# A change to a kernel

A Trainium2 kernel in raw Bass. Each change is traced through the code before it is run; then its result is given, and at the end why.

## The inputs

From the reference program:

~~~python
kernel_name = 'mk_seq_postln_d1_jaxref_r4_b77ff8'
~~~

The reference program's inputs, by name, type and shape:

~~~text
L0_attn_x: float32 [4, 1024, 256]
L0_attn_W_in: float32 [256, 1160]
L0_attn_conv_w: float32 [640, 4]
L0_attn_conv_b: float32 [640]
L0_attn_dt_bias: float32 [8]
L0_attn_A_log: float32 [8]
L0_attn_D: float32 [8]
L0_attn_norm_w: float32 [512]
L0_attn_W_out: float32 [512, 256]
L0_ffn_sg: float32 [704, 256]
L0_ffn_su: float32 [704, 256]
L0_ffn_sd: float32 [256, 704]
L0_ffn_rg: float32 [7, 704, 256]
L0_ffn_ru: float32 [7, 704, 256]
L0_ffn_rd: float32 [7, 256, 704]
L0_ffn_wr: float32 [7, 256]
L0_ffn_rb: float32 [7]
~~~

## The kernel

This version passes the check below. Parts that the changes do not touch are left out, as marked.

~~~python
from contextlib import ExitStack
import numpy as np
import concourse.bass as bass
from concourse import mybir
F32 = mybir.dt.float32
F32R = mybir.dt.float32r
U32 = mybir.dt.uint32
I32 = mybir.dt.int32
ALU = mybir.AluOpType
ACT = mybir.ActivationFunctionType
AX_X = mybir.AxisListType.X
P = 128
# ... lines 13 to 23 left out
NC = 4
BLK = NC * Q
NBLK = T // BLK
# ... lines 27 to 37 left out
NTR = (2 * T + NE * (TILE - 1)) // TILE
NTR += NTR % 2
NTS = T // TILE
# ... lines 41 to 43 left out
class Block:
    def __init__(self, b, par):
        self.b, self.par = b, par
    def next(self):
        return Block(self.b, 1) if self.par == 0 else Block(self.b + 1, 0)
    def prev(self):
        return Block(self.b, 0) if self.par else Block(self.b - 1, 1)
    def count(self, per, n):
        return self.b * (2 * per) + (self.par * per + n)
def count(k, per, n):
    v = k.count(per, n + BIAS)
    return max(v, BIAS) if isinstance(v, int) else v
# ... lines 56 to 119 left out
def mixer(nc, x, xT, W_in, conv_w, conv_b, dt_bias, A_log, Dh, norm_w, W_out, wr, rb, consts, xs,
          pos_all, off_y, share_all, base, cst, table, pads):
    with ExitStack() as ctx:
# ... lines 123 to 172 left out
        after = sb("after", [P, Q], F32R)
# ... lines 174 to 184 left out
        S = sb("S", [NST, DI])
# ... lines 186 to 222 left out
        PX, PG, PD0, PD1, PY, PI = [bank(n) for n in ("PX", "PG", "PD0", "PD1", "PY", "PI")]
# ... lines 224 to 234 left out
        s_hold = sem("s_hold")
        (s_XT, s_xt, s_Bt, s_G, s_D, s_am, s_E, s_Gm, s_xd, s_xw, s_M, s_Y, s_yi, s_t1, s_ya, s_S2, s_ds, s_S,
         s_yz, s_ss, s_ms, s_rs, s_YT, s_yT, s_O, s_r, s_bs, s_mv, s_ve, s_r1, s_x1) = [sem("s_" + n) for n in (
             "XT xt Bt G D am E Gm xd xw M Y yi t1 ya S2 ds S yz ss ms rs YT yT O r bs mv ve r1 x1").split()]
        s_RT, s_rT, s_lg, s_lr, s_lm, s_ex, s_mask, s_rk, s_rr, s_pos, s_dvr = [sem(n) for n in (
            "s_RT s_rT s_lg s_lr s_lm s_ex s_mask s_rk s_rr s_pos s_dvr").split()]
        s_sc, s_scd = sem("s_sc"), sem("s_scd")
        s_xo = [sem("s_xo0"), sem("s_xo1")]
        block = ctx.enter_context(nc.Block())
        def loop(eng, body):
            body(Block(0, 0), True, False)
            with eng.Fori(0, NBLK // 2 - 1) as b:
                body(Block(b, 1), False, False)
                body(Block(b + 1, 0), False, False)
            body(Block(NBLK // 2 - 1, 1), False, True)
        def start(eng, *sems):
            for s in sems:
                eng.sem_inc(s, BIAS)
        s_v = sem("s_v")
        s_pads, s_pad, s_zero = sem("s_pads"), sem("s_pad"), sem("s_zero")
        FIRST, LAST, END = Block(0, 0), Block(NBLK // 2 - 1, 1), Block(NBLK // 2, 0)
# ... lines 256 to 258 left out
        def _(sp):
            for s in s_xo:
                sp.sem_inc(s, 16)
            w_v = W_in.rearrange("(a p) n -> p a n", p=P)
            sp.dma_start(w_raw[:, :, X0:], w_v[:, :, X0:]).then_inc(s_w, 16)
            def load_x(f):
                sp.wait_ge(s_xhi, count(f, 1, 0))
                sp.sem_inc(s_hold, 1)
                sp.wait_ge(s_xlo, count(f, 1, 0))
                sp.sem_inc(s_hold, 1)
                t0 = f.b * (2 * BLK) + f.par * BLK
                sp.dma_start(x_raw[:, :, :], xT[:, :, bass.ds(t0, BLK)]).then_inc(s_xT, 16)
            def load_residual(f):
                sp.wait_ge(s_r, count(f, NC, -NC))
                sp.sem_inc(s_hold, 1)
                g0 = f.b * (2 * NC) + f.par * NC
                sp.dma_start(xres[f.par][:, :, :], x_v[:, bass.ds(g0, NC), :]).then_inc(s_xres[f.par], 16)
            def store(k):
                sp.wait_ge(s_x1, count(k, NC, NC))
                sp.sem_inc(s_hold, 1)
# ... lines 279 to 295 left out
            store(LAST)
# ... lines 297 to 307 left out
        def _(pool):
# ... lines 309 to 314 left out
            def decays(q, c):
# ... lines 316 to 326 left out
                for am, half in ((am_hi, a_hi), (am_lo, a_lo)):
                    last = nc.gpsimd.tensor_tensor(
                        am[:, :, :], half[q.par][:, c, :].bitcast(F32).unsqueeze(2).to_broadcast([P, NH, Q]),
# ... lines 330 to 353 left out
            def rms(k, c):
                pool.wait_ge(s_ss, count(k, NC, c + 1))
                pool.wait_ge(s_r, count(k, NC, c - 1))
                pool.sem_inc(s_hold, 1)
# ... lines 358 to 362 left out
            def deviation(k, c):
                pool.wait_ge(s_mv, count(k, NC, c + 1))
                pool.wait_ge(s_x1, count(k, NC, c))
                pool.sem_inc(s_hold, 1)
# ... lines 367 to 374 left out
            def slot_of(k, c, more, rows_of=None):
# ... lines 376 to 387 left out
                if rows_of:
                    if c == NC - 1:
                        pool.wait_ge(s_pos, count(rows_of, 1, 1))
                        pool.sem_inc(s_hold, 1)
# ... lines 392 to 402 left out
            def body(k, first, last):
# ... lines 404 to 406 left out
                if not last:
                    slot_of(k.next(), 0, 2, None if first else k.prev())
                    if not first:
                        pool.wait_ge(s_sc, k.count(16 * 2 * NC, 0))
                        pool.sem_inc(s_scd, 1)
            loop(pool, body)
            deviation(LAST, NC - 1)
            scatter(LAST.prev(), 0, 2)
            scatter(LAST.prev(), 1, 0)
            scatter(LAST.prev(), 1, 2)
            pool.wait_ge(s_pos, count(LAST, 1, 1))
            pool.sem_inc(s_hold, 1)
            for i in range(2):
                scatter(LAST, i, 0)
                scatter(LAST, i, 2)
            pool.wait_ge(s_sc, END.count(16 * 2 * NC, 0))
        @block.scalar
        def _(act):
# ... lines 425 to 496 left out
            def router_rows(k, half):
                act.wait_ge(s_RT, count(k, 2, half + 1))
                act.wait_ge(s_lg, count(k, 1, 0))
                nc.scalar.activation(x1T[:, 2 * half:2 * half + 2, :, :].rearrange("p c a t -> p (c a t)"),
# ... lines 501 to 576 left out
            router_rows(LAST, 0)
            router_rows(LAST, 1)
            router_exp(LAST)
        @block.vector
        def _(dve):
            start(dve, s_xlo, s_halo, s_dtn, s_dt, s_soft, s_tap, s_Gm, s_xd, s_M, s_t1, s_ya, s_S, s_yz, s_r, s_bs,
                  s_mv, s_x1, s_lr, s_lm, s_mask, s_rr, s_pos, s_dvr)
# ... lines 584 to 734 left out
            def residual(k, c):
                if c == 0:
                    dve.wait_ge(s_xres[k.par], landed(k, 1))
                dve.wait_ge(s_x1, count(k, NC, c))
# ... lines 739 to 745 left out
                dve.sem_inc(s_hold, 1)
                V.bn_aggr(mv[:, :], st6[:, :]).then_inc(s_mv, 1)
            def finish(k, c):
# ... lines 749 to 752 left out
                V.tensor_scalar(x1[k.par][:, c, :], r[:, :], mv[:, 0:1], rln[:, :], ALU.subtract,
                                ALU.mult).then_inc(s_x1, 1)
# ... lines 755 to 812 left out
            def ranks(k):
                dve.wait_ge(s_rk, count(k, 1, 1))
                V.tensor_copy(rk[:, :, :, :].rearrange("p i c e -> p (i c e)"),
                              PY[:, 0:2 * NC * NE]).then_inc(s_rr, 1)
            def slots(k):
                dve.wait_ge(s_rr, count(k, 1, 1))
# ... lines 819 to 840 left out
            def tile_table():
                steps = Steps()
                dve.wait_ge(s_pos, count(LAST, 1, 1))
# ... lines 844 to 949 left out
            residual(LAST, NC - 1)
            finish(LAST, NC - 1)
            logits(LAST)
            choices(LAST)
            ranks(LAST)
            slots(LAST)
            shares(LAST)
            tile_table()
        @block.tensor
        def _(pe):
# ... lines 960 to 983 left out
                    last = mm(PF[DT_TOKENS % 2][:, c * NH:(c + 1) * NH], dtT[:, c * Q:(c + 1) * Q],
                              cst[0:NH, C_ID:C_ID + NH], start=True, stop=True)
                last.then_inc(s_pf, 1)
            def channels(f, u):
                pe.wait_ge(s_pff, count(f, PF_USES, CHANNEL_USE[u] - 1))
                product(PF[CHANNEL_USE[u] % 2][:, :], lambda kt: w_of(kt, X0 + CHANNELS[u] * P, P),
                        lambda kt: (x_hi[:, kt, :], x_lo[:, kt, :])).then_inc(s_pf, 1)
            def sums(f):
                pe.wait_ge(s_pff, count(f, PF_USES, SUMS - 1))
                pe.wait_ge(s_dt, count(f, 1, 1))
                al = a[f.par][:, :, :].rearrange("p c h -> p (c h)")
                for i, m in enumerate((C_INCL, C_GTR, C_ONE)):
                    last = mm(PF[SUMS % 2][:, i * NC * NH:(i + 1) * NC * NH], cst[:, m:m + P], al,
                              start=True, stop=True)
                last.then_inc(s_pf, 1)
            def gates(f, c):
                pe.wait_ge(s_pff, count(f, PF_USES, GATES + c - 1))
                product(PF[(GATES + c) % 2][:, :], lambda kt: x_of(kt, c),
                        lambda kt: w_of(kt, Z0, DI)).then_inc(s_pf, 1)
            def x_tokens(q, c):
                cols = slice(c * Q, (c + 1) * Q)
                if c == 0:
                    pe.wait_ge(s_sil, count(q, 3, 3))
                pe.wait_ge(s_yT, count(q, NC, max(c - 1, 0)))
                for m in range(MX):
                    last = nc.tensor.transpose(PX[:, m * P:(m + 1) * P], xch[q.par][:, m, cols], ident)
                last.then_inc(s_XT, 1)
            def scores(q, c):
                cols = slice(c * Q, (c + 1) * Q)
                if c == 0:
                    pe.wait_ge(s_sil, count(q, 3, 2))
                pe.wait_ge(s_Gm, count(q, NC, c))
                pe.wait_ge(s_Bt, count(q, NC, c))
                pe.wait_ge(s_r, count(q, NC, c - 1))
                mm(PG[:, 0:Q], BT[q.par][:, cols], CT[q.par][:, cols], start=True, stop=True)
                nc.tensor.transpose(PG[:, Q:Q + NST], BT[q.par][:, cols],
                                    cst[0:NST, C_ID:C_ID + NST]).then_inc(s_G, 1)
            def decays(q, c):
                pe.wait_ge(s_am, count(q, NC, c + 1))
                pe.wait_ge(s_E, count(q, NC, c))
                for bank, h in ((PD0, 0), (PD1, NH // 2)):
                    for am in (am_hi, am_lo):
                        last = mm(bank[:, :], after[:, :], am[:, h:h + NH // 2, :].rearrange("p h t -> p (h t)"),
                                  start=(am is am_hi), stop=(am is am_lo))
                last.then_inc(s_D, 1)
            def mix(k, c, first):
                cols = slice(c * Q, (c + 1) * Q)
                pe.wait_ge(s_S, count(k, NC, c))
                if c == 0 and first:
                    pe.wait_ge(s_S0, 1)
                mm(PI[:, :], CT[k.par][:, cols], S[:, :], start=True, stop=True).then_inc(s_yi, 1)
                pe.wait_ge(s_ya, count(k, NC, c))
                if c == 2 and not first:
                    pe.wait_ge(s_lr, count(k, 1, 0))
                if c == 0 and not first:
                    pe.wait_ge(s_rr, count(k, 1, -1))
                pe.wait_ge(s_xd, count(k, NC, c + 1))
                pe.wait_ge(s_M, count(k, NC, c + 1))
                for m in range(MX):
                    mm(PY[:, m * P:(m + 1) * P], xch[k.par][:, m, cols], Dd[:, m, :], start=True, stop=False)
                    for h in (2 * m, 2 * m + 1):
                        last = mm(PY[:, h * HD:(h + 1) * HD], M[c % 2][:, h, :],
                                  xdt[c % 2][:, h * HD:(h + 1) * HD], start=False, stop=(h % 2 == 1))
                last.then_inc(s_Y, 1)
                pe.wait_ge(s_Bt, count(k, NC, c + 1))
                pe.wait_ge(s_xw, count(k, NC, c + 1))
                pe.wait_ge(s_t1, count(k, NC, c + 1))
                mm(PI[0:NST, :], B_tok[c % 2][:, :], xw[c % 2][:, :], start=True, stop=True).then_inc(s_ds, 1)
            def turned(k, c):
                pe.wait_ge(s_xt, count(k, NC, min(c + 2, NC)))
                pe.wait_ge(s_yz, count(k, NC, c + 1))
                for m in range(MX):
                    last = nc.tensor.transpose(PX[:, m * P:(m + 1) * P], yz[c % 2][:, m * P:(m + 1) * P], ident)
                last.then_inc(s_YT, 1)
            def project(k, c, more):
                pe.wait_ge(s_yT, count(k, NC, c + 1))
                pe.wait_ge(s_Gm, count(k, NC, c + 1 + more))
                pe.wait_ge(s_Bt, count(k, NC, c + 1 + more))
                pe.wait_ge(s_r, count(k, NC, c))
                for m in range(MX):
# ... lines 1064 to 1070 stand in the diff
                        at = (i * KT + kt) * P
                        last = nc.tensor.transpose(PY[:, at:at + P],
                                                   x1[k.par][:, 2 * half + i, kt * P:(kt + 1) * P], ident)
                last.then_inc(s_RT, 1)
            def logits(k):
                pe.wait_ge(s_rT, count(k, 2, 2))
                for c in range(NC):
                    for kt in range(KT):
                        last = mm(PY[:, c * NE:(c + 1) * NE], x1T[:, c, kt, :], wr_sb[:, kt, :],
                                  start=(kt == 0), stop=(kt == KT - 1))
                last.then_inc(s_lg, 1)
            def ranks(k):
                pe.wait_ge(s_mask, count(k, 1, 1))
                mk = mask[:, :, :].rearrange("p c e -> p (c e)")
                mm(PY[:, 0:NC * NE], cst[:, C_LESS:C_LESS + P], mk, start=True, stop=True)
                mm(PY[:, NC * NE:2 * NC * NE], cst[:, C_ONE:C_ONE + P], mk, start=True, stop=True).then_inc(s_rk, 1)
            dt_rows(FIRST)
            channels(FIRST, 0)
            pe.wait_ge(s_small, 144)
            dt_tokens(FIRST)
            for u in range(1, 5):
                channels(FIRST, u)
            sums(FIRST)
            pe.wait_ge(s_wlo, 2)
            gates(FIRST, 0)
            gates(FIRST, 1)
            pe.wait_ge(s_Dd, MX + 1)
            decays(FIRST, 0)
            scores(FIRST, 0)
            x_tokens(FIRST, 0)
            gates(FIRST, 2)
            gates(FIRST, 3)
            pe.wait_ge(s_wo, MX)
            def body(k, first, last):
                f = k.next()
                for c in range(NC):
                    q, n = following(k, c)
                    more = 0 if last and n == 0 else 1
                    if c == 3 and more:
                        decays(q, n)
                    mix(k, c, first)
                    if c == 3:
                        if more:
                            scores(q, n)
                            gates(f, 3)
                        turned(k, c)
                        if not first:
                            pe.wait_ge(s_ya, count(k, NC, NC))
                            ranks(k.prev())
                        if more:
                            x_tokens(q, n)
                        project(k, c, more)
                        continue
                    x_tokens(q, n)
                    scores(q, n)
                    decays(q, n)
                    if c == 0:
                        if not last:
                            dt_rows(f)
                            channels(f, 0)
                            dt_tokens(f)
                        turned(k, c)
                        if not last:
                            channels(f, 1)
                            channels(f, 2)
                    if c == 1:
                        if not first:
                            pe.wait_ge(s_ya, count(k, NC, 2))
                            router_rows(k.prev(), 0)
                        if not last:
                            channels(f, 3)
                        if not first:
                            router_rows(k.prev(), 1)
                        turned(k, c)
                        if not last:
                            channels(f, 4)
                        if not first:
                            logits(k.prev())
                    if c == 2:
                        if not last:
                            sums(f)
                            gates(f, 0)
                        turned(k, c)
                        if not last:
                            gates(f, 1)
                            gates(f, 2)
# ... lines 1157 to 1162 stand in the diff
            ranks(LAST)
ROUTED, SHARED, NONE = "routed", "shared", None
PARTS = [(0, GU), (GU, 2 * GU), (2 * GU, WROW)]
def moe(nc, experts, xs, ys, out, pos_all, off_y, share_all, cst, table):
    with ExitStack() as ctx:
        def sb(name, shape, dt=F32):
            return ctx.enter_context(nc.sbuf_tensor(name, shape, dt))
        def bank(name):
            return ctx.enter_context(nc.psum_tensor(name, [P, 512], F32))
        def sem(name):
            return ctx.enter_context(nc.semaphore(name))
        def pair(name, shape, dt=F32):
            return [sb(f"{name}{i}", shape, dt) for i in range(2)]
        w_raw = sb("we_raw", [P, WROW])
        w_hi = pair("we_hi", [P, WROW], F32R)
        w_lo = pair("we_lo", [P, WROW], F32R)
        rows = pair("rows", [P, 2, DM])
        xt_hi = pair("xt_hi", [P, KT, TILE], F32R)
        xt_lo = pair("xt_lo", [P, KT, TILE], F32R)
        gate = pair("gate", [P, TILE])
        h = pair("h", [P, TILE])
        h_hi = pair("h_hi", [P, NCH, TILE], F32R)
        h_lo = pair("h_lo", [P, NCH - 1, TILE], F32R)
        y_sb = pair("y_sb", [P, 2, DM])
        x1r = pair("x1r", [P, 2, DM])
        got = pair("got", [P, 2, 2, DM])
        idx = pair("idx", [P, 4], U32)
        share = pair("share", [P, 4])
        o = pair("o", [P, 2, DM])
        st6 = sb("mst6", [P, 2, 6])
        mv = sb("mmv", [P, 2, 2])
        rstd = sb("mrstd", [P, 2])
        mhalf = sb("mmhalf", [P, 2])
        pos_y = sb("pos_y", [P, 2 * T // P], U32)
        by = sb("by", [P, 2 * T // P])
        inreg = sb("inreg", [P, 2 * T // P])
        hop = sb("hop", [P, 1])
        H = [bank(f"H{i}") for i in range(NCH)]
        PT, PY = bank("PT"), bank("PYo")
        s_part = [sem(f"s_part{i}") for i in range(3)]
        s_rows = [sem("s_rows0"), sem("s_rows1")]
        s_x1r = [sem("s_x1r0"), sem("s_x1r1")]
        s_got = [sem("s_got0"), sem("s_got1")]
        s_ys = [sem("s_ys0"), sem("s_ys1")]
        s_out = [sem("s_out0"), sem("s_out1")]
        (s_wh, s_wl, s_wlp, s_xh, s_xl, s_T, s_gu, s_dn, s_sg, s_h, s_hh, s_hl, s_y, s_yr, s_idx, s_shr,
         s_o, s_mvr, s_rstd, s_mh, s_c, s_pc, s_hold) = [sem("m_" + n) for n in (
             "wh wl wlp xh xl T gu dn sg h hh hl y yr idx shr o mvr rstd mh c pc hold").split()]
        s_v, s_posy = sem("m_v"), sem("m_posy")
        block = ctx.enter_context(nc.Block())
        def steps(eng, step, before=None):
            kind = lambda j: NONE if not 0 <= j < NTR + NTS else ROUTED if j < NTR else SHARED
            def one(j):
                step(Block(j // 2, j % 2), *[kind(j + i) for i in (-1, 0, 1, 2)])
            one(0)
            with eng.Fori(0, NTR // 2 - 2) as b:
                step(Block(b, 1), ROUTED, ROUTED, ROUTED, ROUTED)
                step(Block(b + 1, 0), ROUTED, ROUTED, ROUTED, ROUTED)
            for j in range(NTR - 3, NTR + 1):
                one(j)
            with eng.Fori(NTR // 2, (NTR + NTS) // 2 - 2) as b:
                step(Block(b, 1), SHARED, SHARED, SHARED, SHARED)
                step(Block(b + 1, 0), SHARED, SHARED, SHARED, SHARED)
            for j in range(NTR + NTS - 3, NTR + NTS + 1):
                one(j)
        def sharedno(k):
            return Block(k.b - NTR // 2, k.par)
        def is_(k, j):
            return isinstance(k.b, int) and 2 * k.b + k.par == j
        def rowsof(dram, row):
            return dram[bass.ds(row, TILE), :].rearrange("(a p) d -> p a d", p=P)
        @block.sync
        def _(sp):
            for s in s_out + s_ys:
                sp.sem_inc(s, 16)
            def tile_no(k):
# ... lines 1239 to 1252 stand in the diff
                        sp.wait_ge(s_wh, count(k, 3, i - 2))
                        sp.sem_inc(s_hold, 1)
                        if i < 2:
                            sp.wait_ge(s_wl, count(k, 2, i - 1))
                            sp.sem_inc(s_hold, 1)
                        else:
                            sp.wait_ge(s_wlp, count(k, 1, 0))
# ... lines 1260 to 1266 stand in the diff
                    load(k.next().next(), nxt2)
                kp = k.prev() if prev else None
                if this == SHARED:
                    s = sharedno(k)
                    sp.wait_ge(s_o, count(s, 1, -1))
                    sp.sem_inc(s_hold, 1)
                    sp.dma_start(x1r[k.par][:, :, :], rowsof(xs, tile_no(s) * TILE)).then_inc(s_x1r[k.par], 16)
                if prev == ROUTED:
                    sp.wait_ge(s_y, count(kp, 1, 1))
                    sp.sem_inc(s_hold, 1)
                    sp.dma_start(rowsof(ys, tile_no(kp) * TILE), y_sb[kp.par][:, :, :]).then_inc(s_ys[kp.par], 16)
                if prev == SHARED:
                    s = sharedno(kp)
                    sp.wait_ge(s_o, count(s, 1, 1))
                    sp.sem_inc(s_hold, 1)
                    sp.dma_start(rowsof(out, tile_no(s) * TILE), o[kp.par][:, :, :]).then_inc(s_out[kp.par], 16)
            steps(sp, step)
            for i in range(2):
                sp.wait_ge(s_out[i], 16 * (NTS // 2) + 16)
        @block.gpsimd
        def _(pool):
            for s in (s_wlp, s_idx, s_shr, s_rstd, s_pc):
                pool.sem_inc(s, BIAS)
            nc.gpsimd.memset(mhalf[:, :], -0.5).then_inc(s_mh, 1)
            pool.wait_ge(s_mh, 1)
            def split(k):
                c0, c1 = PARTS[2]
                pool.wait_ge(s_part[2], k.count(16, 16))
                pool.wait_ge(s_wh, count(k, 3, 3))
                pool.wait_ge(s_dn, count(k, 1, -1))
                nc.gpsimd.tensor_tensor(w_lo[k.par][:, c0:c1], w_raw[:, c0:c1], w_hi[k.par][:, c0:c1].bitcast(F32),
                                        ALU.subtract).then_inc(s_wlp, 1)
            split(Block(0, 0))
            def step(k, prev, this, nxt, nxt2):
                if nxt == ROUTED or is_(k, NTR - 1):
                    split(k.next())
                if this == SHARED:
                    s = sharedno(k)
                    if is_(k, NTR):
                        pool.wait_ge(s_posy, 1)
                        for i in range(2):
                            pool.wait_ge(s_ys[i], 16 * (NTR // 2) + 16)
                    pool.wait_ge(s_o, count(s, 1, -1))
                    pool.sem_inc(s_hold, 1)
                    col = s.b * (4 * 2) + 2 * s.par
                    for i in range(2):
                        nc.gpsimd.tensor_copy(idx[k.par][:, 2 * i:2 * i + 2],
                                              pos_y[:, bass.ds(col + 4 * i, 2)]).then_inc(s_idx, 1)
                        nc.gpsimd.tensor_copy(share[k.par][:, 2 * i:2 * i + 2],
                                              share_all[:, bass.ds(col + 4 * i, 2)]).then_inc(s_shr, 1)
                    pool.wait_ge(s_idx, count(s, 2, 2))
                    pool.sem_inc(s_hold, 1)
                    for i in range(2):
                        for half in range(2):
                            pool.indirect_dma_start(
                                out=got[k.par][:, i, half, :], out_offset=None, in_=ys,
                                in_offset=bass.IndirectOffsetOnAxis(ap=idx[k.par][:, 2 * i + half:2 * i + half + 1],
                                                                    axis=0)).then_inc(s_got[k.par], 16)
                if prev == SHARED:
                    s = sharedno(k.prev())
                    pool.wait_ge(s_mvr, count(s, 1, 1))
                    pool.sem_inc(s_hold, 1)
                    nc.gpsimd.tensor_scalar(rstd[:, :], mv[:, :, 1], EPS, None, ALU.add).then_inc(s_pc, 1)
                    pool.wait_ge(s_pc, count(s, 1, 1))
                    nc.gpsimd.tensor_tensor(rstd[:, :], rstd[:, :], mhalf[:, :], ALU.pow).then_inc(s_rstd, 1)
            steps(pool, step)
        @block.scalar
        def _(act):
            for s in (s_wh, s_xh, s_sg, s_hh, s_y):
                act.sem_inc(s, BIAS)
            def split(k, i):
                c0, c1 = PARTS[i]
                act.wait_ge(s_part[i], k.count(16, 16))
                if i < 2:
                    act.wait_ge(s_gu, count(k, NCH, -NCH))
                else:
                    act.wait_ge(s_dn, count(k, 1, -1))
                nc.scalar.activation(w_hi[k.par][:, c0:c1], w_raw[:, c0:c1], ACT.Copy).then_inc(s_wh, 1)
            def split_x(k):
                act.wait_ge(s_T, count(k, 1, 1))
# ... lines 1347 to 1349 left out
            split_x(Block(0, 0))
            for i in range(3):
                split(Block(0, 0), i)
            def step(k, prev, this, nxt, nxt2):
# ... lines 1354 to 1370 left out
                if nxt == ROUTED or is_(k, NTR - 1):
                    for i in range(3):
                        split(k.next(), i)
                if prev == ROUTED:
# ... lines 1375 to 1392 left out
        def _(dve):
            V = nc.vector
            for s in (s_wl, s_xl, s_h, s_hl, s_yr, s_o, s_mvr, s_c):
                dve.sem_inc(s, BIAS)
# ... lines 1397 to 1408 left out
            split_x(Block(0, 0))
            for i in range(2):
                split(Block(0, 0), i)
# ... lines 1412 to 1431 left out
            def combine(k):
# ... lines 1433 to 1437 left out
                for i in range(2):
                    for half in range(2):
                        ins = V.scalar_tensor_tensor(
                            out=o[k.par][:, half, :], in0=got[k.par][:, i, half, :],
                            scalar=share[k.par][:, 2 * i + half:2 * i + half + 1],
                            in1=o[k.par][:, half, :], op0=ALU.mult, op1=ALU.add)
# ... lines 1444 to 1446 left out
                for half in range(2):
                    V.bn_stats(st6[:, half, :], o[k.par][:, half, :]).then_inc(s_c, 1)
                    C.made(1)
                dve.wait_ge(s_c, C.made(0))
                dve.sem_inc(s_hold, 1)
# ... lines 1452 to 1465 left out
            def step(k, prev, this, nxt, nxt2):
# ... lines 1467 to 1486 left out
                if nxt == ROUTED or is_(k, NTR - 1):
# ... lines 1488 to 1506 left out
        def _(pe):
            mm = nc.tensor.matmul
            for s in (s_T, s_gu, s_dn):
                pe.sem_inc(s, BIAS)
            def turn(k):
                pe.wait_ge(s_rows[k.par], landed(k, 1))
                pe.wait_ge(s_xl, count(k, 1, 0))
                for kt in range(KT):
                    for half in range(2):
                        at = kt * TILE + half * P
                        last = nc.tensor.transpose(PT[:, at:at + P], rows[k.par][:, half, kt * P:(kt + 1) * P],
                                                   cst[:, C_ID:C_ID + P])
                last.then_inc(s_T, 1)
            turn(Block(0, 0))
            def down(k, kind):
                wp = k.par if kind == ROUTED else 0
                pe.wait_ge(s_hl, count(k, NCH, NCH))
                if kind == ROUTED:
                    pe.wait_ge(s_wlp, count(k, 1, 1))
                    pe.wait_ge(s_y, count(k, 1, 0))
                else:
                    pe.wait_ge(s_wlp, count(Block(NTR // 2, 0), 1, 1))
                    pe.wait_ge(s_y, count(Block(NTR // 2, 0), 1, 0))
                    pe.wait_ge(s_yr, count(sharedno(k), 1, 0))
                for half in range(2):
                    dst = PY[:, half * DM:(half + 1) * DM]
                    hs = slice(half * P, (half + 1) * P)
# ... lines 1534 to 1543 left out
            def step(k, prev, this, nxt, nxt2):
                wp = k.par if this == ROUTED else 0
# ... lines 1546 to 1556 left out
                if this:
                    pe.wait_ge(s_xl, count(k, 1, 1))
                    if this == ROUTED or is_(k, NTR):
# ... lines 1560 to 1569 left out
def kernel(**inputs):
# ... lines 1571 to 1608 left out
    args = {n: nc.dram_tensor(n, v.shape, F32, kind="ExternalInput").ap() for n, v in arrays.items()}
    args["xs"] = nc.dram_tensor("xs", (NROWS, DM), F32).ap()
    args["ys"] = nc.dram_tensor("ys", (NTR * TILE, DM), F32).ap()
    args["out"] = nc.dram_tensor("out", (T, DM), F32, kind="ExternalOutput").ap()
# ... lines 1613 to 1615 left out
~~~

## The check

Each version is built for the chip and then run in the instruction-level simulator with its race detector on. The run must end, and the outputs must be finite and agree with the reference within bounds. A version can fail by a data race, a semaphore race, a deadlock, NaN or inf, wrong values, a read of memory that it has not written, or a refusal by the build. The simulator fills memory that was never written with NaN and refuses most reads of bytes that still belong to an earlier tile.

## Change 1, to the kernel above

~~~diff
--- before.py
+++ after.py
@@ -1064,7 +1064,7 @@
                     last = mm(PG[:, DM:2 * DM], yT[:, m, :], wo[:, m, :], start=(m == 0), stop=(m == MX - 1))
                 last.then_inc(s_O, 1)
             def router_rows(k, half):
-                pe.wait_ge(s_x1, count(k, NC, NC))
+                pe.wait_ge(s_x1, count(k, NC, 2 * half + 2))
                 pe.wait_ge(s_rT, count(k, 2, half))
                 for i in range(2):
                     for kt in range(KT):
@@ -1157,6 +1157,7 @@
                     project(k, c, more)
             loop(pe, body)
             pe.wait_ge(s_ya, count(LAST, NC, NC))
+            pe.wait_ge(s_rr, count(LAST, 1, 0))
             router_rows(LAST, 0)
             router_rows(LAST, 1)
             logits(LAST)
@@ -1239,14 +1240,17 @@
                 return k.b * 2 + k.par
             def entry(k, i, top):
                 return sp.value_load(table[0:1, i, bass.ds(tile_no(k), 1)], min_val=0, max_val=top)
-            def load(k, kind):
-                sp.wait_ge(s_T, count(k, 1, -1))
-                sp.sem_inc(s_hold, 1)
+            def load_rows(k, kind):
                 if kind == ROUTED:
                     src = rowsof(xs, entry(k, 1, DUMMY))
                 else:
                     src = rowsof(xs, tile_no(sharedno(k)) * TILE)
                 sp.dma_start(rows[k.par][:, :, :], src).then_inc(s_rows[k.par], 16)
+            def load(k, kind, first_tile=False):
+                sp.wait_ge(s_T, count(k, 1, -1))
+                sp.sem_inc(s_hold, 1)
+                if not first_tile:
+                    load_rows(k, kind)
                 if kind == ROUTED or is_(k, NTR):
                     expert = entry(k, 0, NE) if kind == ROUTED else 0
                     for i, (c0, c1) in enumerate(PARTS):
@@ -1260,7 +1264,9 @@
                             sp.sem_inc(s_hold, 1)
                         sp.dma_start(w_raw[:, c0:c1], experts[bass.ds(expert, 1), :, c0:c1].rearrange("e p n -> (e p) n")
                                      ).then_inc(s_part[i], 16)
-            load(Block(0, 0), ROUTED)
+                        if first_tile and i == 0:
+                            load_rows(k, kind)
+            load(Block(0, 0), ROUTED, first_tile=True)
             load(Block(0, 1), ROUTED)
             def step(k, prev, this, nxt, nxt2):
                 if nxt2:
~~~

### Trace

1. The diff, in order.
- `router_rows`: the `s_x1` wait drops from `count(k, NC, NC)` to `count(k, NC, 2 * half + 2)`. It touches PSUM bank PY and reads `x1[k.par]`.
- PE tail: adds `pe.wait_ge(s_rr, count(LAST, 1, 0))` before `router_rows(LAST, 0)`.
- `load` is split into `load_rows` and `load(..., first_tile=False)`. It touches `rows`, `s_rows`, `w_raw`, `s_part`, `table`.
- Inside the part loop, `if first_tile and i == 0: load_rows(k, kind)`.
- The first call passes `first_tile=True`; `load(Block(0, 1), ROUTED)` keeps the old order.

2. Is each x1 chunk written before its transpose? The transposes read `x1[k.par][:, 2 * half + i, ...]` with i in 0, 1. Half 0 reads chunks 0 and 1, half 1 reads chunks 2 and 3. `finish(k, c)` writes `x1[k.par][:, c, :]` and that instruction carries `.then_inc(s_x1, 1)`. With NC = 4, half 0 waits for 4k+2+BIAS, so chunks 0 and 1 have completed; half 1 waits for 4k+4+BIAS. While half 0 runs, DVE may write chunk 2 or 3, which are other bytes of the tile.

3. Are the counts well formed in the loop? For `Block(b, 1).prev()` the wait is on `Block(b, 0)`: 8b+2+BIAS. For `Block(b+1, 0).prev()` it is `Block(b, 1)`: 8b+4+2+BIAS. Both are runtime expressions, as before, and `half` is a Python int. The printed `s_x1` increment is DVE's, in chunk order, so an intermediate threshold names one event.

4. What did the stronger wait protect in PY inside the loop? Take body k at c = 1.
- Y products: `mix(k, 1)` filled PY, and `s_ya, count(k, NC, 2)` is waited just before half 0, covering chunks 0 and 1.
- Ranks of k-2: issued in body k-1 at c = 3, read by DVE with `s_rr`. `mix(k, 0)` waits `count(k, 1, -1)`, which means blocks through k-2.
- Logits of k-2: issued in body k-1 at c = 1; `mix(k-1, 2)` waits `s_lr, count(k-1, 1, 0)`.
- ACT's reads of the transposes: `s_rT, count(k, 2, half)`.

So each earlier reader of the bank closes by its own wait, with block 1 having no older router work.

5. The tail differs: body LAST at c = 3 issues `ranks(LAST.prev())` into PY, then `router_rows(LAST, 0)` overwrites it. Formerly `s_x1` at NC came from `finish(LAST, NC - 1)`, after the DVE loop. Now value 2 may be met much earlier. Can DVE still be copying rank columns out? The added wait is LAST's block number + BIAS, one `s_rr` increment per block through LAST.prev, placed on `tensor_copy(rk..., PY...)`. The start list for DVE includes `s_rr`, so BIAS matches. `s_ya, count(LAST, NC, NC)` covers the last Y, and `mix(LAST, 2)` covered the previous logits.

6. Could that new wait hang? `ranks(LAST.prev())` is ahead of it on PE and increments `s_rk`; it needs `s_mask`. The DVE loop body is left out, but DVE's printed tail only calls `ranks(LAST)`, so the previous one sits in the loop. Its inputs come from PE work already issued, so no cycle shows.

7. x1T and half 1: ACT's copy waits `s_lg, count(k, 1, 0)` before overwriting x1T; half 1 waits for half 0's copy through `s_rT`. `channels(f, 3)` between the halves uses PF under `s_pff`.

8. MoE first load by hand: k = (0, 0). `s_T` at count -1 clamps to BIAS. Part 0: `s_wh` count -2 clamps, `s_wl` -1 clamps. Its DMA issues, then `load_rows` issues rows[0]. Part 1: `s_wh` -1 clamps, `s_wl` 0. Part 2: `s_wh` 0, `s_wlp` 0. All are met by the starting BIAS, so SP never waits for a consumer here although ACT does `split_x` first, which needs rows through `s_T`.

9. Is anything issued twice or skipped? rows[0] gets one DMA of 16 on `s_rows[0]`; `s_part[i]` gets 16 each. `turn(Block(0, 0))` still waits for the rows landing. Destinations `rows` and `w_raw` are distinct, so order between the DMAs carries no data.

10. The expert value now lives across a second `value_load`: parts 1 and 2 use `expert` after `entry(k, 1, DUMMY)`. Two separately returned values are live; no printed line rewrites the first. The Trainium skill does not say how registers are assigned, and nothing printed gives them one register.

11. Forecast: the riskiest access is the tail transpose into PY over rank data, closed by `pe.wait_ge(s_rr, count(LAST, 1, 0))`. The remaining doubt is small: hidden DVE loop order and the live `expert` value. A pass is expected.

Verdict before the run: it passes the check (chance of passing: 88 in 100).

### Result

The version passed the check.

## Why change 1 passed

A near version failed with a data race:

~~~text
PsumBankConflict: PSUM bank conflict (core 0): PE WRITE(PY) and the earlier DVE READ(PY) both use PSUM bank 6, partitions 0-31, and nothing orders them: the earlier instruction is DVE instruction #836 and engine PE is only synchronized with DVE instructions through #834.
Prior Instruction I-2896 : DVE TensorCopy wait:S[s_rk]>=9 out=[dt.float32@rk_set:[[56, 128], [1, 56]]] in=[dt.float32@PY_set:[[512, 128], [1, 56]]]  update:S[s_rr]++1
[cut]
~~~

From that version to this one:

~~~diff
--- before.py
+++ after.py
@@ -1158,4 +1158,5 @@
             loop(pe, body)
             pe.wait_ge(s_ya, count(LAST, NC, NC))
+            pe.wait_ge(s_rr, count(LAST, 1, 0))
             router_rows(LAST, 0)
             router_rows(LAST, 1)
~~~

The place most easily broken is the PE tail. With `count(k, NC, 2 * half + 2)`, `router_rows(LAST, 0)` needs two chunks of LAST in `s_x1`, not four. The old threshold was met only by `finish(LAST, NC - 1)`, in DVE's tail after its loop, so it very likely also ordered PE behind DVE's earlier copy of rank columns from PY; the loop's order is left out.

`ranks(k.prev())` in the last body fills PY, and DVE's `V.tensor_copy(rk...)` reads `PY[:, 0:2 * NC * NE]` and increments `s_rr`. The tail's `s_ya` wait covers Y, not this copy. `pe.wait_ge(s_rr, count(LAST, 1, 0))` does: one increment per block through LAST.prev, plus BIAS.

The near version lacks just that line. Its message names a PE write to PY against DVE `TensorCopy` #836, which increments `s_rr` and reads 56 columns, with PE synchronized only through #834. That is the rank copy.

Inside the loop, `mix` at c = 0 waits `s_rr, count(k, 1, -1)` before PY is refilled, so the weaker wait exposes nothing there.

The deciding rule, that two engines on one PSUM bank and partitions need an order, is in the message, and the Trainium skill's PSUM page agrees, calling a collision a hardware error.

The trace in hindsight. Step 5 decided it: it named the rank copy and the added `s_rr` wait, and the near version's message shows that pair. Step 6 rested on the left-out DVE loop body, step 7 partly on left-out ACT lines, and step 10 on unknown register assignment. The pass settles, for the simulator, that the new wait does not hang and that `expert` stays good across the second `value_load`. The early start of the transposes in steps 2 and 4 drew no race report either.

To carry over. When a semaphore threshold is lowered, list the other readers of the same PSUM bank that the old threshold happened to cover, and check the code after the loop separately, where the loop's own waits do not recur.
